# Word-table build and source lookup on the Vector engine: one-hots, PSUM layout and selection reworked

A Trainium2 kernel in raw Bass, reviewed for correctness before it was run.

## The reference

~~~python
import numpy as np
import jax
import jax.numpy as jnp
def _softmax(x, axis=-1):
    return jax.nn.softmax(x, axis=axis)
def _gelu(x):
    return jax.nn.gelu(x, approximate=True)
def _silu(x):
    return jax.nn.silu(x)
def _sigmoid(x):
    return jax.nn.sigmoid(x)
def _layernorm(x, axis=-1, eps=1e-05):
    m = jnp.mean(x, axis=axis, keepdims=True)
    v = jnp.var(x, axis=axis, keepdims=True)
    return (x - m) / jnp.sqrt(v + eps)
def _scatter_add(tgt, idx, src, axis=0):
    return tgt.at[idx].add(src)
def _segment_sum(src, seg, n):
    return jax.ops.segment_sum(src, seg, n)
kernel_name = 'mk_gnn_resnorm_d1_gnn_r32_838e1e'
def setup_inputs(seed: int=0):
    np.random.seed(seed)
    _w = jnp.asarray
    def _rec_inputs():
        import jax
        import jax.numpy as jnp
        _gk = jax.random.key(seed)
        x = -0.0008691 + 1 * jax.random.normal(jax.random.fold_in(_gk, 1), (50000, 128), jnp.float32)
        src = jax.random.randint(jax.random.fold_in(_gk, 2), (25000,), 0, 50000, jnp.int32)
        dst = jnp.minimum((50000 * jax.random.uniform(jax.random.fold_in(_gk, 3), (25000,)) ** 2.0).astype(jnp.int32), 49999)
        _o = jnp.argsort(dst, stable=True)
        src = src[_o]
        dst = dst[_o]
        edge_attr_16 = -0.000191324 + 0.999809 * jax.random.normal(jax.random.fold_in(_gk, 11), (25000, 16), jnp.float32)
        return (x, src, dst, edge_attr_16)
    x, src, dst, edge_attr_16 = _rec_inputs()
    def _L0_gnn_setup():
        import jax, jax.numpy as jnp
        import numpy as np
        N_NODES = 10000
        N_EDGES = 10000
        IN_CH = 128
        LAYER = 128
        EDGE_DIM = 16
        def _edge_conv(x, src, dst, edge_attr, W, b, denom):
            msg = jnp.concatenate([x[src], edge_attr], axis=1) @ W + b
            s = jax.ops.segment_sum(msg, dst, num_segments=x.shape[0])
            return s / denom[:, None]
        key = jax.random.key(seed)
        ks = jax.random.split(key, 12)
        def w(k, shp):
            fan_in = shp[0]
            return jax.random.normal(k, shp, dtype=jnp.float32) / jnp.sqrt(jnp.float32(fan_in))
        return {'x': jax.random.normal(ks[0], (N_NODES, IN_CH), dtype=jnp.float32), 'edge_attr': jax.random.normal(ks[1], (N_EDGES, EDGE_DIM), dtype=jnp.float32), 'edge_index': jax.random.randint(ks[2], (2, N_EDGES), 0, N_NODES, dtype=jnp.int32), 'W0': w(ks[3], (IN_CH + EDGE_DIM, LAYER)), 'b0': jnp.zeros((LAYER,), jnp.float32), 'W1': w(ks[4], (LAYER + EDGE_DIM, LAYER)), 'b1': jnp.zeros((LAYER,), jnp.float32), 'W2': w(ks[5], (2 * LAYER + EDGE_DIM, LAYER)), 'b2': jnp.zeros((LAYER,), jnp.float32), 'W3': w(ks[6], (3 * LAYER + EDGE_DIM, LAYER)), 'b3': jnp.zeros((LAYER,), jnp.float32)}
    _L0_gnn_all = _L0_gnn_setup()
    _L0_gnn_in = {k: v for k, v in _L0_gnn_all.items() if k in ('W0', 'b0', 'W1', 'b1', 'W2', 'b2', 'W3', 'b3')}
    del _L0_gnn_all
    return {'x': x, 'src': src, 'dst': dst, 'edge_attr_16': edge_attr_16, 'L0_gnn_W0': _L0_gnn_in['W0'], 'L0_gnn_b0': _L0_gnn_in['b0'], 'L0_gnn_W1': _L0_gnn_in['W1'], 'L0_gnn_b1': _L0_gnn_in['b1'], 'L0_gnn_W2': _L0_gnn_in['W2'], 'L0_gnn_b2': _L0_gnn_in['b2'], 'L0_gnn_W3': _L0_gnn_in['W3'], 'L0_gnn_b3': _L0_gnn_in['b3']}
def reference(x, src, dst, edge_attr_16, L0_gnn_W0, L0_gnn_b0, L0_gnn_W1, L0_gnn_b1, L0_gnn_W2, L0_gnn_b2, L0_gnn_W3, L0_gnn_b3):
    import jax
    import jax.numpy as jnp
    def _L0_gnn_ref(x, edge_attr, edge_index, W0, b0, W1, b1, W2, b2, W3, b3):
        import jax, jax.numpy as jnp
        import numpy as np
        N_NODES = 10000
        N_EDGES = 10000
        IN_CH = 128
        LAYER = 128
        EDGE_DIM = 16
        def _edge_conv(x, src, dst, edge_attr, W, b, denom):
            msg = jnp.concatenate([x[src], edge_attr], axis=1) @ W + b
            s = jax.ops.segment_sum(msg, dst, num_segments=x.shape[0])
            return s / denom[:, None]
        src, dst = (edge_index[0], edge_index[1])
        counts = jax.ops.segment_sum(jnp.ones((src.shape[0],), x.dtype), dst, num_segments=x.shape[0])
        denom = jnp.maximum(counts, 1.0)
        h = _edge_conv(x, src, dst, edge_attr, W0, b0, denom)
        outputs = [h]
        for W, b in ((W1, b1), (W2, b2), (W3, b3)):
            cat = jnp.concatenate(outputs, axis=1)
            z = _edge_conv(cat, src, dst, edge_attr, W, b, denom)
            outputs.append(z)
        return outputs[-1]
    edge_index = jnp.stack([src, dst])
    x = _layernorm(x + _L0_gnn_ref(x, edge_attr_16, edge_index, L0_gnn_W0, L0_gnn_b0, L0_gnn_W1, L0_gnn_b1, L0_gnn_W2, L0_gnn_b2, L0_gnn_W3, L0_gnn_b3), axis=-1)
    return x
_drawn_inputs = setup_inputs
def setup_inputs(seed=0):
    import zlib
    import numpy as np
    out = dict(_drawn_inputs(seed))
    spreads = {'L0_gnn_b0': (0.0, 0.415),
     'L0_gnn_b1': (0.0, 0.477),
     'L0_gnn_b2': (0.0, 0.525),
     'L0_gnn_b3': (0.0, 0.1)}
    factors = {}
    for name, (base, spread) in spreads.items():
        noise = np.random.default_rng([zlib.crc32(name.encode()), seed]).standard_normal(out[name].shape)
        drawn = base * np.exp(spread * noise) if base else spread * noise
        out[name] = jnp.asarray(drawn.astype(out[name].dtype))
    for name, factor in factors.items():
        out[name] = (out[name] * factor).astype(out[name].dtype)
    return out
~~~

## The kernel before

This version passed the check below.

Parts that the change does not touch are left out, as marked.

~~~python
import concourse.bass as bass
from concourse import mybir
from concourse.alu_op_type import AluOpType as ALU
from contextlib import ExitStack
P = 128
N, D, E, DE = 50000, 128, 25000, 16
T = (E + P - 1) // P
HALF = 7
BODY = 2 * HALF
IT = T // BODY
CT = 200
CG = 4
CW = CG * P
CIT = CT // (2 * CG)
NSEG = CT * P
WIN = 512
HI = (N + P - 1) // P
EW = DE + 4
EP = 3 * DE + 4
ES64 = 64
UNITS = T // HALF
EQ = 4
NQ = UNITS // EQ
WORDS = 49
FRONT, LAST = 4, 3
BLOCKS = ((0, 0), (0, 1), (0, 2), (1, 0), (1, 1), (2, 0))
EK = DE + 1
ES = len(BLOCKS) * EK
LR = 13
LCH = N // (P * LR)
LREST = N - LCH * LR * P
RING = 4
ZRING = 2
RUNITS = (0, 60, 66, 70, 76, 90, 110, 130, 160, CT)
LUNITS = (0, 60, 70, 80, 90, 110, 130, 150, 170, T)
SUNITS = (0, 24, 28, 32, 40, 60, 80, 110, 150, CT)
MUNITS = (0, 20, 24, 28, 40, 60, 88, 120, 152, T)
CUNITS = (0, 10, 12, 14, 16, 18, 20, 22, 24, UNITS)
NU = len(RUNITS) - 1
GS = 12
GN, GPK = CT // 2, 6
RB4 = 4
OHG = 6
PAYS = 2
W1 = D + PAYS
MB = 4
LROUND = (None, 2, 2, 8)
LSTAGE = (None, 7, 7)
LLAST = 4
SLOTS = 18
MARKS_AT, LOOK_AT_G, PACK_AT = 4, 11, 25
VISIT = 3
LROWS = 4
NEEDED = 32768.0
def spread_chunks(n, places):
    return [(2 * i + 1) * places // (2 * n) for i in range(n)]
ROUND_UNITS = (None, SUNITS, SUNITS, RUNITS)
LPLACE = [None] + [spread_chunks(n, u[1] // 2) for n, u in zip(LROUND[1:], ROUND_UNITS[1:])]
LNR = LROUND[1]
WRING = 6
LBASE = (None, 0, LNR + LSTAGE[1], LNR + LSTAGE[1] + LROUND[2] + LSTAGE[2])
SBASE = (None, LNR, LNR + LSTAGE[1] + LROUND[2])
LB = 10
LOOK_UNIT, EDGE_UNIT = 6, 13
SPAN = LR * P
XRUN = 16
XPIECES = -(-N // (P * XRUN))
ZROWS = 16
NZ = 2 * IT * P * ZROWS
PADROW = N + 176
SCH = T * P // 4
EARLY = 8
EPS = 1e-5
f32, bf16, f16 = mybir.dt.float32, mybir.dt.bfloat16, mybir.dt.float16
i32, u32 = mybir.dt.int32, mybir.dt.uint32
ACT = mybir.ActivationFunctionType
AX = mybir.AxisListType
# ... lines 78 to 100 left out
def gnn_kernel(nc, x, dst_t, prev_t, src_t, dst_rows, ea, wt, wr, vt, v3, part_of_block, unit_table, out):
    TB = nc.dram_tensor("part_rows", [NSEG + 1, 3 * D], f32).ap()
    TB3 = TB.rearrange("r (f c) -> (r f) c", c=D)
    XZ = nc.dram_tensor("x_and_z_of_nodes", [NZ, 2 * D], f32).ap()
    XZ2 = XZ.rearrange("r (f c) -> (r f) c", c=D)
    XZ3 = XZ.rearrange("r (f c) -> r f c", c=D)
    SEA = nc.dram_tensor("sorted_features", [T * P, DE], f32).ap()
    SLD = nc.dram_tensor("src_low_rows", [T, P], f16).ap()
    LLD = nc.dram_tensor("listed_low_rows", [T, P], f16).ap()
    SDT, SPT, SST = (nc.dram_tensor(f"sorted_{n}_t", [P * (T + 1), 1], i32).ap() for n in ("dst", "prev", "src"))
    with ExitStack() as ctx:
        sb = lambda n, s, d: ctx.enter_context(nc.sbuf_tensor(n, s, d))
        pb = lambda n: ctx.enter_context(nc.psum_tensor(n, [P, 512], f32))
        sem = lambda n: ctx.enter_context(nc.semaphore(n))
        UT = sb("UT", [P, NSEG + 2 * P], f32)
        ECS_ = sb("EC", [P, (CT + 4) * EW], f32)
        EC = ECS_[:, :]
        ECv = EC[:, 0:CT * EW].rearrange("p (c w) -> p c w", w=EW)
        OH = ECS_[:, 0:OHG * 4 * P].rearrange("p (g j w) -> p g j w", g=OHG, j=2)
        G = sb("G", [P, BODY, W1], f32)
        SX = sb("SX", [P, 6 * 4 * D], f32)
        S = SX[:, 0:BODY * P].rearrange("p (j w) -> p j w", w=P)
        listed = lambda a: SX[:, a * CT:(a + 1) * CT]
        LZ = ECS_[:, 0:4 * WRING * D].rearrange("p (j w) -> p j w", w=2 * D)
        US = SX[:, BODY * P:BODY * P + 2 * CW]
        LATE = sb("LATE", [P, CW + 3 * D + 2 * D + 3 * CT], f32)
        ET = LATE[:, 0:CW].bitcast(bf16).rearrange("p (b w) -> p b w", w=CW)
        M = LATE[:, CW:CW + 3 * D]
        WE = LATE[:, CW + 3 * D:CW + 5 * D].bitcast(bf16)
        V6 = LATE[:, CW + 5 * D:CW + 5 * D + 3 * CT].bitcast(bf16).rearrange("p (c w) -> p c w", w=6)
        FAR = US[:, 0:HALF * P].rearrange("p (j w) -> p j w", w=P)
        identx = sb("identx", [P, 2 * P], f32)
        identf = identx[:, 1:P + 1]
        WEM = sb("WEM", [P, 3], f32)
        AC = sb("AC", [P, (CT + HALF + 1) * 6], f32)
        ACv = AC[:, 0:CT * 6].rearrange("p (c w) -> p c w", w=6)
        WEF, WER = AC[:, 0:CW], AC[:, CW:2 * CW]
        ZERO = sb("ZERO", [P, CW], f32)
# ... lines 139 to 178 left out
        AREA = 8584
# ... lines 180 to 191 left out
        TABH, TABL = (listed(13).bitcast(f16)[:, w * CT:(w + 1) * CT] for w in (0, 1))
# ... lines 193 to 200 left out
        list_hi2, list_block2 = nodes, nodec[:, :].bitcast(i32)
        node_u = idx[:, 0:CT].bitcast(u32)
        area = sb("area", [P, AREA], f32)
        at = [0]
# ... lines 205 to 227 left out
            if len(shape) > 1:
                ap = ap.rearrange(f"p ({' '.join(names_)}) -> p {' '.join(names_)}", **dict(zip(names_[1:], shape[1:])))
            return ap
        RX, RZ = in_counts([1, D]), in_counts([D])
        shift, sd, rs = (in_counts([RING, LR]) for _ in range(3))
        dev, stat = in_counts([RING, 4, LR]), in_counts([RING, LR, 6])
        l2_at = [a[:, 0:T].bitcast(u32) for a in (nlo, shi)]
        SA = carve([BODY, 2 * P], bf16, 2)
        EF_START = at[0]
        EF = carve([2, EQ * HALF, DE], f32, 4)
        EB = carve([2, EQ * HALF, EP], bf16, 2)
        WEP = EF.rearrange("p b j w -> p (b j w)")[:, 0:6 * D].bitcast(bf16).rearrange("p (c w) -> p c w", w=4 * D)
        EB_END = at[0]
        LA = carve([2, HALF, P], f16, 2)
        OHW = carve([2, HALF, WORDS + 1], f16, 2)
        WI = carve([5, WORDS], i32, 4)
        WF = carve([3, WORDS], f32, 4)
        TAB = carve([2, WORDS], f16, 2)
        JUNK = LA.rearrange("p b j w -> p (b j w)")[:, 0:BODY * 2 * WORDS].rearrange("p (j w) -> p j w", w=2 * WORDS)
        ZH = ZERO[:, :].bitcast(f16)
        LOOK_AT = at[0]
        SLO = carve([2, HALF * P], f16, 2)
        OS = carve([2, HALF * P], f16, 2)
        LOOK_END = at[0]
        at[0] = LOOK_AT
        SA2 = carve([2, HALF, P], bf16, 2)
        HOT = carve([2, HALF, HALF + 1], bf16, 2)
        V32 = carve([2, HALF, HALF + 1, 6], bf16, 2)
        at[0] = LOOK_END
        ECS = carve([2 * CG, len(BLOCKS), EK], bf16, 2)
        ECR = carve([2 * CG, EK], f32, 4)
        at[0] = LOOK_AT
        SLOF = carve([10 * D + 3 * ES], f32, 4)
        WT, RB, VT = SLOF[:, 0:4 * D], SLOF[:, 4 * D:10 * D], SLOF[:, 10 * D:10 * D + 3 * ES]
        at[0] = 0
        HS3 = carve([2, CG, 4 * D], f32, 4)
        LIST_AT = at[0]
        MLO = carve([3, HALF, P], f16, 2)
        MHI = carve([3, HALF, CT], f16, 2)
        assert at[0] <= LOOK_END
        at[0] = LIST_AT
        OSL = carve([3, HALF * P], f16, 2)
        LJUNK = carve([4, CT], bf16, 2)
        assert at[0] <= LOOK_END
        at[0] = LIST_AT
        CLO = carve([2, HALF, P], bf16, 2)
        CHOT = carve([2, HALF, HALF + 1], bf16, 2)
# ... lines 275 to 277 left out
        XL = carve([RING - 1, LR * D], f32, 4)
        XLS = [XL[:, b, :] for b in range(RING - 1)] + [LATE[:, 0:LR * D]]
        ZL = carve([ZRING, LR * D], f32, 4)
# ... lines 281 to 284 left out
        SJUNK = carve([SCH], bf16, 2)
        SBELOW = carve([P], f32, 4)
        SOWN = carve([P], f32, 4)
        SEF = carve([HALF, DE], f32, 4)
        SACC = carve([T * P // SCH + 2], f32, 4)
        SPOS = carve([3, HALF], u32, 4)
        SPART = carve([4], i32, 4)
        SPAY = carve([2, HALF], i32, 4)
        DB = UT[:, 0:T * P]
        SG = [pb("segp0"), pb("segp1")]
        LP = [pb("lp0"), pb("lp1")]
        TP, XB = pb("tp"), pb("xb")
        HP = [pb("hp0"), pb("hp1")]
        PBANK = HP + SG
        TPB = [TP[:, :].bitcast(bf16)[:, b * CW:(b + 1) * CW] for b in (0, 1)]
        LPS = [LP[b][:, w * 2 * P:w * 2 * P + CT] for b in (0, 1) for w in (0, 1)]
        LOWS = G[:, :, :].rearrange("p j w -> p (j w)")[:, 0:LROWS * HALF * P // 2].bitcast(f16).rearrange("p (b w) -> p b w", w=HALF * P)
        names = (
            "ld_dst ld_prev ld_src ld_w const dve tick pool_tick  pe_tick tick_sp pool_chain "
            "flags_in flags_mm order_known ld_bc ld_sort sort_dve rank_ready sorted "
            "prep_done ut_clear zrow zfill we_ready "
            "far row_built summed "
            "e_split e_built e_mm e_added x_summed src_turned src_copied src_stored ec_ready es_hi es_rest es_mid ecs_full et_mm et_copied "
            "oh_built tab_mm tab_ready os_built look_mm looked a_built a_mm a_added list_ready "
            "p_mm p_act weights_mm weights_in sc_ready cleared "
            "places_known lows_turned lows_copied lows_stored chunks_ready mk_built mk_mm marked tb_ready lk_built lk_mm found2 c2_hot c2_built c2_mm c2_added "
            "at_ready updated final_ready z_added z_made y_var y_sd y_shift y_normed z_put "
            "ln_stat ln_sd shift_ready act_normed rest_in rest_done rest_out link_ln").split()
        s = {n: sem(n) for n in names}
        two = lambda n: [sem(f"{n}{b}") for b in (0, 1)]
        gat = [sem(f"gathered{j}") for j in range(8)]
        row_here = [None] + [[sem(f"row_here{k}_{j}") for j in range(GS // 2)] for k in (1, 2, 3)]
        ones_built, group_summed, first_added, rest_copied = ([None] + [sem(f"{n}{k}") for k in (1, 2, 3)] for n in ("ones_built", "group_summed", "first_added", "rest_copied"))
        scaled = [None] + [sem(f"scaled{k}") for k in (1, 2)]
        final_here = gat[0:WRING]
        final_base = [(32 if j % 4 < 3 else 16) * (UNITS // 2) for j in range(WRING)]
        scat = two("scattered")
        ld_lows = [sem(f"ld_lows{b}") for b in range(LROWS)]
        ld_ea, ld_lo, st_p = (two(n) for n in "ld_ea ld_lo st_p".split())
        ld_xz, st_o = ([sem(f"{n}{q}") for q in range(RING)] for n in ("ld_xz", "st_o"))
        block = ctx.enter_context(nc.Block())
        view = lambda t: t.rearrange("(g j p) c -> g p j c", p=P, j=CG)
        trows = view(TB[1:NSEG + 1, :])
        own_row = lambda b, w: UT[:, b * w:b * w + D]
        own_rows = lambda b, n, w: UT[:, b * w:(b + n) * w].rearrange("p (j w) -> p j w", w=w)[:, :, 0:D]
        own_pay = lambda q: UT[:, 0:T * W1].rearrange("p (b w) -> p b w", w=W1)[:, :, D + q]
        RBANK = SG + HP
        LN_ROWS = LCH * SPAN
# ... lines 333 to 336 left out
        ov = out[0:LN_ROWS, :].rearrange("(g p r) c -> g p (r c)", p=P, r=LR)
        one = lambda ap, g: ap[bass.ds(g, 1)]
        rows4 = lambda ap: ap.rearrange("o p j c -> (o p) j c")
        tile4 = lambda ap: ap.rearrange("p (j c) -> p j c", c=D)
        within = lambda value, most: nc.s_assert_within(value, 0, most, skip_runtime_bounds_check_because="a block or a row within its window, by the masks and the ranks it is packed from")
        def seg_steps(e):
            e.wait_ge(s["ec_ready"], 1)
            return e.value_load(counts[0:1, 0:1], min_val=1, max_val=CIT)
        def list_counts(e, which):
            e.wait_ge(s["list_ready"], 1)
            return [e.value_load(counts[0:1, c:c + 1], min_val=1, max_val=m) for c, m in which]
        UNITS_R, UNITS_L, GROUPS, PAIRS = (1, NU), (2, NU), (4, CT // 2), (5, T // 2)
        UNITS_S, GROUPS_S, UNITS_M, BLOCKS_M = (8, NU), (9, CT // 2), (10, NU), (11, T)
# ... lines 350 to 352 left out
        SCATTERS = HALF * 4 * 16
# ... lines 354 to 357 left out
        def _(e):
# ... lines 359 to 401 left out
            def load_lows(c):
                if c >= 2:
                    e.wait_ge(s["os_built"], c - 1)
                e.dma_start(SLO[:, c % 2, :], SLD[c * HALF:(c + 1) * HALF, :].rearrange("t p -> (t p)").partition_broadcast(P)).then_inc(ld_lo[c % 2], 16)
            e.wait_ge(s["src_copied"], 1)
# ... lines 407 to 421 left out
            for i in range(CIT):
                with e.If(n_fill <= i):
                    for g in (i * 2, i * 2 + 1):
                        e.dma_start(trows[g], ZERO[:, 0:3 * D].unsqueeze(1).to_broadcast([P, CG, 3 * D])).then_inc(s["zfill"], 16)
            n_s = seg_steps(e)
            def store_products(g):
# ... lines 428 to 459 left out
            nested(e, n_s, SLOTS, CIT, step)
            e.wait_ge(s["list_ready"], 1)
            e.sem_inc(s["tick_sp"], 1)
            for b in (0, 1):
# ... lines 464 to 488 left out
        def _(e):
# ... lines 490 to 506 left out
            g.memset(identx[:, :], 0.0)
            g.iota(iotap[:, :], [[0, 1]], base=0, channel_multiplier=1, allow_small_or_imprecise_dtypes=True).then_inc(s["const"], 1)
            e.wait_ge(s["const"], 2)
            g.affine_select(out=tri[:, :], in_=tri[:, :], compare_op=ALU.is_ge, fill=0.0, base=0, pattern=[[1, P]], channel_multiplier=-1)
# ... lines 511 to 630 left out
        def _(e):
# ... lines 632 to 644 left out
            e.wait_ge(s["weights_mm"], 2)
            a.copy(RB[:, 0:2 * D], HP[0][:, 0:2 * D]).then_inc(s["weights_in"], 1)
            e.wait_ge(s["weights_mm"], 3)
            a.copy(M[:, :], TP[:, 0:3 * D]).then_inc(s["weights_in"], 1)
            e.wait_ge(s["weights_mm"], 4)
            a.copy(WEF[0:ES, 0:3 * D], HP[1][0:ES, 0:3 * D]).then_inc(s["weights_in"], 1)
            e.wait_ge(s["prep_done"], 1)
            e.wait_ge(s["ut_clear"], 2)
            e.wait_ge(s["src_turned"], 1)
            a.copy(srct[:, :], HP[0][0:T // 2, 0:2 * P]).then_inc(s["src_copied"], 1)
            def row_ones(u):
                rows = S[:, (u % 2) * HALF:(u % 2 + 1) * HALF, :]
                if u >= 2:
                    e.wait_ge(s["summed"], BODY + (u - 1) * HALF)
                if u:
                    e.wait_ge(s["row_built"], 2 * u)
# ... lines 661 to 667 left out
            def x_out(u):
                for q, lo in ((0, 0), (1, FRONT)):
                    a.load(win[0:1], s0r[0:1, u * HALF + lo:u * HALF + lo + 1])
                    w = a.snap(win[0], min_val=0, max_val=T * P - 1)
                    e.wait_ge(s["summed"], BODY + u * HALF + (FRONT if q == 0 else HALF))
                    if u or q:
                        e.wait_ge(s["x_summed"], 3 * (u * 2 + q))
# ... lines 675 to 679 left out
            def clear_sums(u):
                for q in (0, 1):
                    e.dma_start(zfill[2 * clear_at.index(u) + q], ZERO[:, 0:D].unsqueeze(1).to_broadcast([P, ZROWS, D])).then_inc(s["cleared"], 16)
                    lo = (2 * clear_at.index(u) + q) * P * XRUN
                    if lo < N:
# ... lines 685 to 738 left out
            REST_AT = SBASE[1] + 2
# ... lines 740 to 769 left out
        def _(e):
# ... lines 771 to 822 left out
            def ranks(out, base, before, upto, totals):
# ... lines 824 to 829 left out
                link(v.tensor_scalar(out, out, -1.0, None, ALU.add))
            def loop_steps(total, step, at_, least):
                n = 2 * CG * P
                link(v.tensor_scalar(cf[:, 2:3], total, -0.5, float(n) / step, ALU.add, ALU.mult))
# ... lines 834 to 836 left out
            JUNKF = nlo
# ... lines 838 to 855 left out
            link(v.tensor_tensor(units(xoff)[:, :, FRONT:HALF], units(rela)[:, :, FRONT:HALF], spread(rela, FRONT, LAST), ALU.subtract))
            start = lambda j: units(xoff)[:, :, j]
            for q, js in ((0, (3, 2, 1)), (1, (6, 5))):
                word = xpack[:, q * UNITS:(q + 1) * UNITS]
# ... lines 860 to 892 left out
                    link(v.tensor_scalar(ints[:, et], of, sh, 1, ALU.logical_shift_right, ALU.bitwise_and))
                    link(v.tensor_scalar(floats[:, et], ints[:, et], k, 1.0, ALU.mult, ALU.add))
                    if sh == 1:
                        link(v.tensor_scalar(out, out, 1.0, None, ALU.add))
                    link(v.tensor_tensor(out, out, floats[:, et], ALU.mult))
            floats = nodec
            two_to_bits(bits_src[:, et], dsti[:, et])
            link(v.tensor_tensor(value[:, et], bits_src[:, et], flag[:, et], ALU.mult))
            link(v.tensor_scalar(ints[:, et], dsti[:, et], 3, 127, ALU.logical_shift_right, ALU.bitwise_and))
            link(v.tensor_copy(lod[:, et], ints[:, et]))
            link(v.tensor_scalar(ints[:, et], dsti[:, et], 10, None, ALU.logical_shift_right))
            link(v.tensor_copy(hid[:, et], ints[:, et]))
            def word_ones(c):
                b = c % 2
                if c >= 2:
                    e.wait_ge(s["tab_mm"], c - 1)
                v.tensor_tensor(LA[:, b, :, :], iotah[:, 0:P].unsqueeze(1).to_broadcast([P, HALF, P]),
                                lod[:, c * HALF:(c + 1) * HALF].unsqueeze(2).to_broadcast([P, HALF, P]), ALU.is_equal)
                k = slice(c * HALF, (c + 1) * HALF)
                spread_out = lambda t: t[:, k].unsqueeze(2).to_broadcast([P, HALF, WORDS])
                link(v.tensor_tensor(OHW[:, b, :, 0:WORDS], iota[:, 0:WORDS].unsqueeze(1).to_broadcast([P, HALF, WORDS]), spread_out(hid), ALU.is_equal))
                v.tensor_tensor(OHW[:, b, :, 0:WORDS], OHW[:, b, :, 0:WORDS], spread_out(value), ALU.mult).then_inc(s["oh_built"], 1)
            def edge_split(i):
                e.wait_ge(s["et_mm"], i * 2 + 2)
                of = ECv[:, i * 2 * CG:(i + 1) * 2 * CG, 0:EK]
                v.tensor_copy(ECS[:, :, 0:3, :], of.unsqueeze(2).to_broadcast([P, 2 * CG, 3, EK])).then_inc(s["es_hi"], 1)
                e.wait_ge(s["es_hi"], i + 1)
                v.tensor_tensor(ECR[:, :, :], of, ECS[:, :, 0, :], ALU.subtract).then_inc(s["es_rest"], 1)
                e.wait_ge(s["es_rest"], i + 1)
                v.tensor_copy(ECS[:, :, 3:5, :], ECR[:, :, :].unsqueeze(2).to_broadcast([P, 2 * CG, 2, EK])).then_inc(s["es_mid"], 1)
                e.wait_ge(s["es_mid"], i + 1)
                v.tensor_tensor(ECS[:, :, 5, :], ECR[:, :, :], ECS[:, :, 3, :], ALU.subtract).then_inc(s["ecs_full"], 1)
            for c in range(UNITS):
                word_ones(c)
            e.wait_ge(s["tab_mm"], UNITS)
            word, t1, t2, t3, t4 = (WI[:, q, :] for q in range(5))
            link(v.tensor_copy(word, TP[:, 0:WORDS]))
            def ones_in(out, of, a1, a2):
                link(v.tensor_scalar(a1, of, 1, 0x55, ALU.logical_shift_right, ALU.bitwise_and))
                link(v.tensor_tensor(a1, of, a1, ALU.subtract))
# ... lines 933 to 939 left out
            link(v.tensor_copy(word_count[:, :], t3))
            e.sem_inc(s["oh_built"], 1)
            e.wait_ge(s["tab_mm"], UNITS + 1)
            f1, f2, f3 = (WF[:, q, :] for q in range(3))
            link(v.tensor_copy(f1, TP[:, 2 * P:2 * P + WORDS]))
            link(v.tensor_tensor_scan(f2, f1, f1, 0.0, ALU.add, ALU.bypass))
            link(v.tensor_tensor(f1, f2, f1, ALU.subtract))
            link(v.tensor_tensor(f1, f1, TP[:, P:P + WORDS], ALU.add))
            link(v.tensor_tensor(f1, f1, word_count[:, :], ALU.subtract))
            link(v.tensor_scalar(f1, f1, 256.0, None, ALU.mult))
            link(v.tensor_tensor(f1, f1, word, ALU.add))
            link(v.tensor_scalar(t1, f1, 2048.0, None, ALU.add))
            link(v.tensor_scalar(t2, t1, 12, None, ALU.logical_shift_right))
            link(v.tensor_copy(f2, t2))
            link(v.tensor_scalar(TAB[:, 0, :], f2, 16.0, None, ALU.mult))
            link(v.scalar_tensor_tensor(out=f3, in0=f2, scalar=-4096.0, in1=f1, op0=ALU.mult, op1=ALU.add))
            link(v.tensor_scalar(TAB[:, 1, :], f3, 1.0 / 256.0, None, ALU.mult))
            e.sem_inc(s["tab_ready"], 1)
            link(v.tensor_scalar(ints[:, et], srci[:, et], 10, None, ALU.logical_shift_right))
            link(v.tensor_copy(his[:, et], ints[:, et]))
            def one_hot_src(c):
                b = c % 2
                e.wait_ge(ld_lo[b], 16 * (c // 2 + 1))
                if c >= 2:
                    e.wait_ge(s["look_mm"], c - 1)
                v.tensor_scalar(OS[:, b, :], SLO[:, b, :], iotap[:, 0:1], None, ALU.is_equal).then_inc(s["os_built"], 1)
            def select(c):
                e.wait_ge(s["look_mm"], c + 1)
                for j in range(HALF):
                    k = slice(c * HALF + j, c * HALF + j + 1)
                    bank, at_ = (LP, HP)[c % 2][j // FRONT], (j % FRONT) * 2 * WORDS
                    last = v.scalar_tensor_tensor(out=JUNK[:, (c % 2) * HALF + j, :], in0=iota2[:, :, :].rearrange("p q w -> p (q w)"),
                                                  scalar=his[:, k], in1=bank[:, at_:at_ + 2 * WORDS], op0=ALU.is_equal, op1=ALU.mult, accum_out=idx[:, k])
                last.then_inc(s["looked"], 1)
            one_hot_src(0)
            for c in range(UNITS):
                if c + 1 < UNITS:
                    one_hot_src(c + 1)
                select(c)
            e.wait_ge(s["looked"], UNITS)
            two_to_bits(bits_src[:, et], srci[:, et])
            link(v.tensor_scalar(ints[:, et], idx[:, et], 256.0, None, ALU.mult))
            i1, i2, i3 = dsti[:, et], list_block[:, et], bits_src[:, et]
            present = nodes[:, et]
            link(v.tensor_scalar(i1, ints[:, et], 8, None, ALU.logical_shift_right))
            link(v.tensor_copy(idx[:, et], i1))
            link(v.tensor_scalar(ints[:, et], ints[:, et], 255, None, ALU.bitwise_and))
            link(v.tensor_tensor(i1, ints[:, et], i3, ALU.bitwise_and))
            link(v.tensor_scalar(present, i1, 0.0, None, ALU.is_gt))
            link(v.tensor_scalar(i1, i3, -1.0, None, ALU.add))
            link(v.tensor_tensor(i1, ints[:, et], i1, ALU.bitwise_and))
            ones_in(i1, i1, i2, ints[:, et])
            link(v.tensor_tensor(idx[:, et], idx[:, et], i1, ALU.add))
            link(v.scalar_tensor_tensor(out=idx[:, et], in0=idx[:, et], scalar=1.0, in1=present, op0=ALU.add, op1=ALU.mult))
            v.memset(idx[:, T:CT], 0.0)
            link(v.memset(seg[:, T:CT], 0.0))
            link(v.tensor_scalar(flag[:, et], idx[:, et], 0.0, None, ALU.is_gt))
            e.sem_inc(s["flags_in"], 1)
            for w, arr in ((0, idx), (2, seg)):
                link(v.tensor_scalar(dsti[:, :], arr[:, 0:CT], 1.0 if w else 0.0, None, ALU.add))
                link(v.tensor_scalar(previ[:, :], dsti[:, :], 8, None, ALU.logical_shift_right))
# ... lines 1001 to 1018 left out
            def edge_parts(q):
# ... lines 1020 to 1024 left out
                hi_, mid, lo = (EB[:, b, :, w:w + DE] for w in (0, EW, EW + DE))
                c = slice(q * EQ * HALF, (q + 1) * EQ * HALF)
                v.tensor_copy(EB[:, b, :, DE + 1], nh[:, c])
                v.tensor_copy(EB[:, b, :, DE + 2], nl[:, c])
# ... lines 1029 to 1050 left out
            def list_build(c):
                b = c % 2
                if c >= 2:
                    e.wait_ge(s["a_mm"], c - 1)
                chunk = slice(c * HALF, (c + 1) * HALF)
                v.tensor_tensor(SA2[:, b, :, :], iotah[:, 0:P].unsqueeze(1).to_broadcast([P, HALF, P]),
# ... lines 1057 to 1059 left out
                v.tensor_tensor(V32[:, b, :, :, :], V6[:, chunk, :].unsqueeze(2).to_broadcast([P, HALF, HALF + 1, 6]),
                                HOT[:, b, :, :].unsqueeze(3).to_broadcast([P, HALF, HALF + 1, 6]), ALU.mult).then_inc(s["a_built"], 1)
            def list_add(c):
                v.load(crows[1:2], list_block[0:1, c * HALF:c * HALF + 1])
                at_ = v.snap(crows[1], min_val=0, max_val=CT * 6)
                e.wait_ge(s["a_mm"], c + 1)
                to = AC[:, bass.ds(at_, (HALF + 1) * 6)]
                link(v.tensor_tensor(to, to, HP[c % 2][:, 0:(HALF + 1) * 6], ALU.add))
# ... lines 1068 to 1148 left out
            def look_build(c):
                b = c % LROWS
                e.wait_ge(ld_lows[b], 16 * (c // LROWS + 1))
                if c >= 3:
                    e.wait_ge(s["lk_mm"], ((c - 2) * HALF + 1) // 2)
                v.tensor_scalar(OSL[:, c % 3, :], LOWS[:, b, :], iotap[:, 0:1], None, ALU.is_equal).then_inc(s["lk_built"], 1)
            def look_select(p):
                e.wait_ge(s["lk_mm"], p + 1)
# ... lines 1157 to 1191 left out
            def needed_build(c):
# ... lines 1193 to 1199 left out
                v.tensor_tensor(C48[:, b, :, :, :], V6[:, places_of(c), :].unsqueeze(2).to_broadcast([P, HALF, HALF + 1, 6]),
                                CHOT[:, b, :, :].unsqueeze(3).to_broadcast([P, HALF, HALF + 1, 6]), ALU.mult).then_inc(s["c2_built"], 1)
            def needed_add(c):
                v.load(crows[1:2], list_block2[0:1, c * HALF:c * HALF + 1])
# ... lines 1204 to 1206 left out
                if c:
                    e.wait_ge(s["c2_added"], c)
                v.tensor_tensor(to, to, LP[c % 2][:, 0:48], ALU.add).then_inc(s["c2_added"], 1)
            def lists_done():
                link(v.tensor_scalar(cnt2, cnt2, 1.0, None, ALU.max))
# ... lines 1212 to 1254 left out
            e.wait_ge(s["x_summed"], 6 * UNITS)
            e.wait_ge(s["summed"], T + BODY)
            edge_split(1)
            list_rows(((0, nlo), (2, nhi), (4, node_e)))
# ... lines 1259 to 1279 left out
            LOOKS = HALF * CUNITS[1] // 2
# ... lines 1281 to 1379 left out
            def add_first(k, g, word, n):
# ... lines 1381 to 1384 left out
                if g == 0:
                    v.tensor_copy(UT[:, 0:width], bank[:, 0:width]).then_inc(first_added[k], 1)
                else:
                    e.wait_ge(rest_copied[k], g)
                    to = UT[:, bass.ds(w, width)]
                    v.tensor_tensor(to, to, bank[:, 0:width], ALU.add).then_inc(first_added[k], 1)
                v.tensor_copy(UT[:, bass.ds(w + width, 2 * width)], bank[:, width:3 * width]).then_inc(rest_copied[k], 1)
            LAG = 4
            def round_(k, count, groups):
# ... lines 1394 to 1434 left out
            def scale_rows(k):
                w = W1 if k == 1 else D
                def unit(u):
                    for b in range(MUNITS[u], MUNITS[u + 1], MB):
                        own = own_rows(b, MB, w)
                        v.tensor_tensor(own, own, inv_l2[:, b:b + MB].unsqueeze(2).to_broadcast([P, MB, D]), ALU.mult).then_inc(scaled[k], 1)
                unit(0)
                nested(e, n_m, 1, NU, unit)
# ... lines 1443 to 1504 left out
        def _(e):
# ... lines 1506 to 1513 left out
            t.matmul(LP[1][:, 0:T], ones[:, :], flag[:, 0:T], start=True, stop=True)
            t.matmul(HP[0][:, 0:T], row0[:, :], flag[:, 0:T], start=True, stop=True).then_inc(s["flags_mm"], 1)
            e.wait_ge(s["ld_w"], 16 * 7)
            w0, w1, w2a, w2b = (WT[:, q * D:(q + 1) * D] for q in range(4))
# ... lines 1518 to 1521 left out
            t.matmul(HP[0][:, D:2 * D], w1, RB[:, 4 * D:5 * D], start=True, stop=False)
            t.matmul(HP[0][:, D:2 * D], w2a, RB[:, 5 * D:6 * D], start=False, stop=True).then_inc(s["weights_mm"], 1)
            e.wait_ge(s["weights_in"], 2)
            t.matmul(TP[:, 0:3 * D], w0, RB[:, 0:3 * D], start=True, stop=True).then_inc(s["weights_mm"], 1)
            t.matmul(HP[1][0:ES, 0:3 * D], VT[:, 0:ES], RB[:, 0:3 * D], start=True, stop=False)
            t.matmul(HP[1][0:ES, D:3 * D], VT[:, ES:2 * ES], RB[:, 3 * D:5 * D], start=False, stop=False)
            t.matmul(HP[1][0:ES, 2 * D:3 * D], VT[:, 2 * ES:3 * ES], RB[:, 5 * D:6 * D], start=False, stop=True).then_inc(s["weights_mm"], 1)
            for w in (0, 1):
                last = t.transpose(HP[0][0:T // 2, w * P:(w + 1) * P], src_low[:, w * (T // 2):(w + 1) * (T // 2)], identf)
# ... lines 1531 to 1538 left out
            def row_start(word, j):
                if j == 0:
                    return 0
                bits = 9 * (j - 1)
                return within(t.snap(t.snap(word, min_val=0, max_val=2 ** 27 - 1) >> bits & 511), (FRONT - 1) * P)
            def x_unit(u):
                t.load(xwin, xpack[0:1, u::UNITS])
                for q, lo, hi in ((0, 0, FRONT), (1, FRONT, HALF)):
                    if u:
                        e.wait_ge(s["x_summed"], 3 * (u * 2 - 1 + q))
# ... lines 1549 to 1557 left out
            def edge_chunk(c):
# ... lines 1559 to 1561 left out
                if c >= 2:
                    e.wait_ge(s["e_added"], c - 1)
                t.matmul(LP[b][:, :], ZH[:, 0:P], ZH[:, 0:CW], start=True, stop=False)
                for j in range(HALF):
                    k = block_start(ewin[0], j, ES64)
                    for w in (0, 1):
                        last = t.matmul(LP[b][:, bass.ds(k + w * ES64, EP)], SA[:, b * HALF + j, w * P:(w + 1) * P],
                                        EB[:, q % 2, (c % EQ) * HALF + j, 0:EP], start=False, stop=j == HALF - 1 and w == 1)
                last.then_inc(s["e_mm"], 1)
            def word_sums(c):
                e.wait_ge(s["oh_built"], c + 1)
                for j in range(HALF):
                    last = t.matmul(TP[:, 0:WORDS], LA[:, c % 2, j, :], OHW[:, c % 2, j, 0:WORDS], start=c + j == 0, stop=c == UNITS - 1 and j == HALF - 1)
                last.then_inc(s["tab_mm"], 1)
            def edge_turn(g):
                b = g % 2
                if b == 0:
                    e.wait_ge(s["ecs_full"], g // 2 + 1)
                e.wait_ge(s["et_copied"], g + 2)
                for j in range(CG):
                    last = t.transpose(TPB[b][0:ES, j * P:(j + 1) * P], ECS[:, b * CG + j, :, :].rearrange("p c w -> p (c w)"), ident[:, :])
                last.then_inc(s["et_mm"], 1)
            def look_up(c):
                b = c % 2
                e.wait_ge(s["os_built"], c + 1)
                if c >= 2:
                    e.wait_ge(s["looked"], c - 1)
                for j in range(HALF):
                    bank, at_ = (LP, HP)[b][j // FRONT], (j % FRONT) * 2 * WORDS
                    last = t.matmul(bank[:, at_:at_ + 2 * WORDS], OS[:, b, j * P:(j + 1) * P], TAB[:, :, :].rearrange("p q w -> p (q w)"), start=True, stop=True)
                last.then_inc(s["look_mm"], 1)
            def words_done():
                e.wait_ge(s["oh_built"], UNITS + 1)
                t.matmul(TP[:, P:P + WORDS], tri[:, :], word_count[:, :], start=True, stop=True)
                t.matmul(TP[:, 2 * P:2 * P + WORDS], ones[:, :], word_count[:, :], start=True, stop=True).then_inc(s["tab_mm"], 1)
            def list_chunk(c):
                b = c % 2
                e.wait_ge(s["a_built"], c + 1)
                if c >= 2:
                    e.wait_ge(s["a_added"], c - 1)
                for j in range(HALF):
                    last = t.matmul(HP[b][:, 0:(HALF + 1) * 6], SA2[:, b, j, :], V32[:, b, j, :, :].rearrange("p k w -> p (k w)"), start=j == 0, stop=j == HALF - 1)
                last.then_inc(s["a_mm"], 1)
            for u in range(UNITS):
                x_unit(u)
                if u < LOOK_UNIT:
                    for c in range(u * 5, min(u * 5 + 5, UNITS)):
                        word_sums(c)
                    if u == LOOK_UNIT - 1:
                        words_done()
                        e.wait_ge(s["tab_ready"], 1)
                        e.sem_inc(s["pe_tick"], 1)
                elif u < EDGE_UNIT:
# ... lines 1615 to 1626 left out
            e.wait_ge(s["e_added"], UNITS)
            e.wait_ge(s["a_added"], UNITS)
            e.sem_inc(s["pe_tick"], 1)
            def products(g):
                b = g % 2
                e.wait_ge(s["et_copied"], g + 3)
                for j in range(CG):
                    e.wait_ge(s["p_act"], g * 4 + j + 1)
                    c = slice(j * P, (j + 1) * P)
                    t.matmul(PBANK[j][:, :], ET[:, b, c], WE[:, :], start=True, stop=False)
                    t.matmul(PBANK[j][:, 0:3 * D], UT[:, (g * CG + j) * P:(g * CG + j + 1) * P], M[:, :], start=False, stop=True).then_inc(s["p_mm"], 1)
            edge_turn(0)
            edge_turn(1)
            def dst_before(dst, known):
                e.wait_ge(s["flags_in"], known)
                t.matmul(LP[0][:, 0:CT], identx[:, 0:P], dst, start=True, stop=False)
                t.matmul(LP[0][:, 1:CT], identx[:, P:2 * P], dst[:, 0:CT - 1], start=False, stop=True).then_inc(s["flags_mm"], 1)
            def first_ranks(known):
                e.wait_ge(s["flags_in"], known)
# ... lines 1646 to 1689 left out
            LOOKS = HALF * CUNITS[1] // 2
# ... lines 1691 to 1763 left out
def kernel(x, src, dst, edge_attr_16, L0_gnn_W0, L0_gnn_b0, L0_gnn_W1, L0_gnn_b1, L0_gnn_W2, L0_gnn_b2, L0_gnn_W3, L0_gnn_b3):
# ... lines 1765 to 1780 left out
    vt = np.concatenate([np.tile(v.T, (1, len(BLOCKS))) for v in we[:3]], axis=1)
    v3 = np.tile(we[3], (len(BLOCKS), 1))
# ... lines 1783 to 1789 left out
    unit_table = np.tile(table.astype(np.float32), (P, 1))
# ... lines 1791 to 1794 left out
    args = {k: nc.dram_tensor(k + "_in", v.shape, mybir.dt.from_np(v.dtype), kind="ExternalInput").ap() for k, v in arrays.items()}
    out = nc.dram_tensor("out_rows", (N, D), f32, kind="ExternalOutput").ap()
# ... lines 1797 to 1800 left out
~~~

## The change

The word one-hots are now made by one two-operation `tensor_scalar` per column, with two per-partition scalars, in place of a compare followed by a multiply. The lookup adds the high and low halves of the table in PSUM, so each edge column takes 49 words instead of 98 and a unit of seven columns fits in one bank. Selection becomes one multiply by a prebuilt word one-hot and one reduction per unit, in place of seven accumulating instructions. Double buffers and two new semaphores, `hot_words` and `words_in`, keep the stages overlapped.

~~~diff
--- before.py
+++ after.py
@@ -242,9 +242,10 @@
         OHW = carve([2, HALF, WORDS + 1], f16, 2)
         WI = carve([5, WORDS], i32, 4)
         WF = carve([3, WORDS], f32, 4)
         TAB = carve([2, WORDS], f16, 2)
-        JUNK = LA.rearrange("p b j w -> p (b j w)")[:, 0:BODY * 2 * WORDS].rearrange("p (j w) -> p j w", w=2 * WORDS)
+        PICKED = LA.rearrange("p b j w -> p (b j w)")[:, 0:2 * 2 * HALF * WORDS].bitcast(f32).rearrange("p (b j w) -> p b j w", b=2, w=WORDS)
+        WORD_HOT = OHW[:, :, :, 0:WORDS]
         ZH = ZERO[:, :].bitcast(f16)
         LOOK_AT = at[0]
         SLO = carve([2, HALF * P], f16, 2)
         OS = carve([2, HALF * P], f16, 2)
@@ -304,9 +305,9 @@
             "flags_in flags_mm order_known ld_bc ld_sort sort_dve rank_ready sorted "
             "prep_done ut_clear zrow zfill we_ready "
             "far row_built summed "
             "e_split e_built e_mm e_added x_summed src_turned src_copied src_stored ec_ready es_hi es_rest es_mid ecs_full et_mm et_copied "
-            "oh_built tab_mm tab_ready os_built look_mm looked a_built a_mm a_added list_ready "
+            "oh_built tab_mm tab_ready os_built hot_words look_mm looked words_in a_built a_mm a_added list_ready "
             "p_mm p_act weights_mm weights_in sc_ready cleared "
             "places_known lows_turned lows_copied lows_stored chunks_ready mk_built mk_mm marked tb_ready lk_built lk_mm found2 c2_hot c2_built c2_mm c2_added "
             "at_ready updated final_ready z_added z_made y_var y_sd y_shift y_normed z_put "
             "ln_stat ln_sd shift_ready act_normed rest_in rest_done rest_out link_ln").split()
@@ -907,12 +908,12 @@
                 if c >= 2:
                     e.wait_ge(s["tab_mm"], c - 1)
                 v.tensor_tensor(LA[:, b, :, :], iotah[:, 0:P].unsqueeze(1).to_broadcast([P, HALF, P]),
                                 lod[:, c * HALF:(c + 1) * HALF].unsqueeze(2).to_broadcast([P, HALF, P]), ALU.is_equal)
-                k = slice(c * HALF, (c + 1) * HALF)
-                spread_out = lambda t: t[:, k].unsqueeze(2).to_broadcast([P, HALF, WORDS])
-                link(v.tensor_tensor(OHW[:, b, :, 0:WORDS], iota[:, 0:WORDS].unsqueeze(1).to_broadcast([P, HALF, WORDS]), spread_out(hid), ALU.is_equal))
-                v.tensor_tensor(OHW[:, b, :, 0:WORDS], OHW[:, b, :, 0:WORDS], spread_out(value), ALU.mult).then_inc(s["oh_built"], 1)
+                for j in range(HALF):
+                    k = slice(c * HALF + j, c * HALF + j + 1)
+                    last = v.tensor_scalar(OHW[:, b, j, 0:WORDS], iotah[:, 0:WORDS], hid[:, k], value[:, k], ALU.is_equal, ALU.mult)
+                last.then_inc(s["oh_built"], 1)
             def edge_split(i):
                 e.wait_ge(s["et_mm"], i * 2 + 2)
                 of = ECv[:, i * 2 * CG:(i + 1) * 2 * CG, 0:EK]
                 v.tensor_copy(ECS[:, :, 0:3, :], of.unsqueeze(2).to_broadcast([P, 2 * CG, 3, EK])).then_inc(s["es_hi"], 1)
@@ -962,22 +963,33 @@
                 e.wait_ge(ld_lo[b], 16 * (c // 2 + 1))
                 if c >= 2:
                     e.wait_ge(s["look_mm"], c - 1)
                 v.tensor_scalar(OS[:, b, :], SLO[:, b, :], iotap[:, 0:1], None, ALU.is_equal).then_inc(s["os_built"], 1)
-            def select(c):
+                k = slice(c * HALF, (c + 1) * HALF)
+                if c >= 2:
+                    e.wait_ge(s["looked"], c - 1)
+                v.tensor_tensor(WORD_HOT[:, b, :, :], iotah[:, 0:WORDS].unsqueeze(1).to_broadcast([P, HALF, WORDS]),
+                                his[:, k].unsqueeze(2).to_broadcast([P, HALF, WORDS]), ALU.is_equal).then_inc(s["hot_words"], 1)
+            def pick(c):
+                b = c % 2
                 e.wait_ge(s["look_mm"], c + 1)
-                for j in range(HALF):
-                    k = slice(c * HALF + j, c * HALF + j + 1)
-                    bank, at_ = (LP, HP)[c % 2][j // FRONT], (j % FRONT) * 2 * WORDS
-                    last = v.scalar_tensor_tensor(out=JUNK[:, (c % 2) * HALF + j, :], in0=iota2[:, :, :].rearrange("p q w -> p (q w)"),
-                                                  scalar=his[:, k], in1=bank[:, at_:at_ + 2 * WORDS], op0=ALU.is_equal, op1=ALU.mult, accum_out=idx[:, k])
-                last.then_inc(s["looked"], 1)
+                e.wait_ge(s["hot_words"], c + 1)
+                if c >= 2:
+                    e.wait_ge(s["words_in"], c - 1)
+                v.tensor_tensor(PICKED[:, b, :, :], WORD_HOT[:, b, :, :],
+                                LP[b][:, 0:HALF * WORDS].rearrange("p (j w) -> p j w", w=WORDS), ALU.mult).then_inc(s["looked"], 1)
+            def gather_words(c):
+                e.wait_ge(s["looked"], c + 1)
+                v.reduce_sum(idx[:, c * HALF:(c + 1) * HALF], PICKED[:, c % 2, :, :], AX.X).then_inc(s["words_in"], 1)
             one_hot_src(0)
             for c in range(UNITS):
                 if c + 1 < UNITS:
                     one_hot_src(c + 1)
-                select(c)
-            e.wait_ge(s["looked"], UNITS)
+                pick(c)
+                if c:
+                    gather_words(c - 1)
+            gather_words(UNITS - 1)
+            e.wait_ge(s["words_in"], UNITS)
             two_to_bits(bits_src[:, et], srci[:, et])
             link(v.tensor_scalar(ints[:, et], idx[:, et], 256.0, None, ALU.mult))
             i1, i2, i3 = dsti[:, et], list_block[:, et], bits_src[:, et]
             present = nodes[:, et]
@@ -1586,10 +1598,10 @@
                 e.wait_ge(s["os_built"], c + 1)
                 if c >= 2:
                     e.wait_ge(s["looked"], c - 1)
                 for j in range(HALF):
-                    bank, at_ = (LP, HP)[b][j // FRONT], (j % FRONT) * 2 * WORDS
-                    last = t.matmul(bank[:, at_:at_ + 2 * WORDS], OS[:, b, j * P:(j + 1) * P], TAB[:, :, :].rearrange("p q w -> p (q w)"), start=True, stop=True)
+                    for q in (0, 1):
+                        last = t.matmul(LP[b][:, j * WORDS:(j + 1) * WORDS], OS[:, b, j * P:(j + 1) * P], TAB[:, q, :], start=q == 0, stop=q == 1)
                 last.then_inc(s["look_mm"], 1)
             def words_done():
                 e.wait_ge(s["oh_built"], UNITS + 1)
                 t.matmul(TP[:, P:P + WORDS], tri[:, :], word_count[:, :], start=True, stop=True)
~~~

## The check

The check is the build for the chip, then a run in the instruction-level simulator with its race detector on. The run must end, and the outputs must be finite and agree with the reference within bounds. The ways it can end:

A. it passes
B. a data race: two accesses to the same memory (SBUF, PSUM or DRAM) that nothing orders, a PSUM bank conflict among them
C. a semaphore race: a wait that different increments can meet, or an increment or clear that is not ordered with a wait and can change what the wait sees
D. deadlock or hang: instructions wait on each other for ever, whether the build finds the cycle, the simulator stops, or the run times out
E. NaN or inf turns up in an output or on the way
F. wrong values: finite, but they differ from the reference by more than the check allows
G. a read of memory that was never written or still holds another tile's data, or an access out of bounds
H. the build refuses the kernel: no space, an operand or instruction that the hardware rules do not allow, or a check of the builder such as low-precision accumulation
I. the chip stops the program with an error

## The review, before the run

**PSUM accumulation.** `LP[b][:, j * WORDS:(j + 1) * WORDS]` gives 7·49 = 343 fp32 columns, under 512. Each column group runs `start=q == 0`, then `q == 1`, before the next group starts. The Trainium skill's PSUM page says a starting matmul clears written-bits over the whole bank but leaves the data. Group j is already complete when group j+1 clears its bits, and no two groups are open at once. Safe.

**LP bank reuse.**
- `pick(c)` waits `look_mm` ≥ c+1 before it reads LP[c%2].
- `look_up(c)` waits `looked` ≥ c−1, which `pick(c-2)` supplies, before it overwrites that bank.
- HP is no longer touched here.
- The later `edge_chunk` writes LP using EB, whose `nh` and `nl` columns are filled after the lookup. Its exact wait is not shown.

**WORD_HOT on OHW.**
- The last PE reads of OHW are covered by the wait on `tab_mm` ≥ UNITS.
- `one_hot_src(c)` waits `looked` ≥ c−1 before rewriting slot c%2. `pick(c-2)` was issued two trips earlier, so the wait can be met.
- The same-engine read after write is closed by `e.wait_ge(s["hot_words"], c + 1)`.
- OHW must now live through the lookup. It lies between LA and TAB, and the old JUNK (on LA) and TAB were live then, so a new overlap is unlikely.

**PICKED on LA.** 2·2·7·49 = 1372 f16 elements become 686 fp32, exactly [2, 7, 49] and the range JUNK used. SA, EF and EB are whole numbers of words, so the start is 4-byte aligned. `pick(c)` waits `words_in` ≥ c−1, supplied by `gather_words(c-2)`. `gather_words(c)` waits `looked` ≥ c+1.

**Trips and deadlock.**
- Trip c issues `one_hot_src(c+1)`, `pick(c)`, `gather_words(c-1)`. The tail issues `gather_words(27)`.
- `words_in` ends at 28 and the final wait asks for 28. `os_built`, `hot_words` and `looked` each reach 28.
- PE at unit c needs `os_built` c+1 and `looked` c−1. Both precede `pick(c)` on DVE, so there is no cycle.
- SP's `load_lows` still follows `os_built`, incremented after SLO is read.

**word_ones.** Only the last of seven `tensor_scalar` instructions increments `oh_built`. Completion is in order on the engine, and the old `select` used the same last-only pattern. The removed `link` guarded the in-place multiply, which no longer exists. `tab_mm` ≥ c−1 still protects LA and OHW.

**Numerics.**
- TAB[0] is 16·f2 with f2 about 1563 at most, exact in f16.
- TAB[1] is f3/256 with |f3| ≤ 2048, also exact.
- Their fp32 sum is f1/256 with f1 under 2^23, so it is exact, and the later ×256 recovers f1.
- The other 48 products are zero times finite values.
- The bit values reach 128 and fit in f16. Word indices 0..48 are exact.

**Less certain places.**
- `hid[:, k]` and `value[:, k]` are now two pointer scalars of one instruction. The VectorE page requires a shared dtype, and the declarations are hidden. `hid` used to be compared with `iota` rather than `iotah`, which suggests fp32, and `value` is probably fp32 too.
- `.bitcast(f32)` widens an f16 view. Sizes and offsets divide, but no other widening cast is visible.
- Two semaphores are added. The visible list comes to about 154, and reuse such as `final_here = gat[0:WRING]` hints at thrift.
- `looked` now means "PSUM read", not "idx written". The visible consumer moved to `words_in`; a hidden waiter would be a race.
- `TAB[:, 1, :]` as a matmul operand starts at byte 98, which is element-aligned.

The place that deserves the least trust is the build legality of the new two-scalar instruction and the widened view. The synchronisation closes at every step shown.

Chances: A 77%, B 6%, C 2%, D 2%, E 1%, F 3%, G 2%, H 6%, I 1%.

Forecast: A

## The result

The version passed the check. It also gave the right result on a Trainium2 chip.

## An earlier try

An earlier version of this change failed with a data race:

~~~text
RaceCondition: Single-core race (core 0)
WRITE(area) without proper synchronization with prior op READ(area) which is DVE instruction #321, but this WRITE is only synchronized with DVE instructions through #318.
Prior Instruction I-8763 : DVE TensorTensor wait:S[hot_words]>=1 out=[dt.float32@area_set+4144:[[8584, 128], [1, 343]]] in=[dt.float16@area_set+10080:[[17168, 128], [50, 7], [1, 49]], dt.float32@lp0_set:[[512, 128], [1, 343]]] op=AluOpType.mult  update:S[looked]++1
Current Instruction I-8767 : DVE TensorTensor out=[dt.float16@area_set+10080:[[17168, 128], [50, 7], [1, 49]]] in=[dt.float16@iotah_set:[[256, 128], [0, 7], [1, 49]], dt.float32@nhi_set+14:[[200, 128], [1, 7], [0, 49]]] op=AluOpType.is_equal  update:S[hot_words]++1
~~~

From that version to this one:

~~~diff
--- before.py
+++ after.py
@@ -959,24 +959,28 @@
             link(v.tensor_scalar(ints[:, et], srci[:, et], 10, None, ALU.logical_shift_right))
             link(v.tensor_copy(his[:, et], ints[:, et]))
             def one_hot_src(c):
                 b = c % 2
                 e.wait_ge(ld_lo[b], 16 * (c // 2 + 1))
                 if c >= 2:
                     e.wait_ge(s["look_mm"], c - 1)
                 v.tensor_scalar(OS[:, b, :], SLO[:, b, :], iotap[:, 0:1], None, ALU.is_equal).then_inc(s["os_built"], 1)
                 k = slice(c * HALF, (c + 1) * HALF)
+                if c >= 2:
+                    e.wait_ge(s["looked"], c - 1)
                 v.tensor_tensor(WORD_HOT[:, b, :, :], iotah[:, 0:WORDS].unsqueeze(1).to_broadcast([P, HALF, WORDS]),
                                 his[:, k].unsqueeze(2).to_broadcast([P, HALF, WORDS]), ALU.is_equal).then_inc(s["hot_words"], 1)
             def pick(c):
                 b = c % 2
                 e.wait_ge(s["look_mm"], c + 1)
                 e.wait_ge(s["hot_words"], c + 1)
+                if c >= 2:
+                    e.wait_ge(s["words_in"], c - 1)
                 v.tensor_tensor(PICKED[:, b, :, :], WORD_HOT[:, b, :, :],
                                 LP[b][:, 0:HALF * WORDS].rearrange("p (j w) -> p j w", w=WORDS), ALU.mult).then_inc(s["looked"], 1)
             def gather_words(c):
                 e.wait_ge(s["looked"], c + 1)
                 v.reduce_sum(idx[:, c * HALF:(c + 1) * HALF], PICKED[:, c % 2, :, :], AX.X).then_inc(s["words_in"], 1)
             one_hot_src(0)
             for c in range(UNITS):
                 if c + 1 < UNITS:
                     one_hot_src(c + 1)
~~~

## Which parts matter

Each of these was run through the same check:

- the change without its part at lines 911 to 914 (from `k = slice(c * HALF, (c + 1) * HALF)`) of the kernel before: passed the check
- the change without its part at lines 1590 to 1591 (from `bank, at_ = (LP, HP)[b][j // FRONT], (j % FRONT) * 2 * WORDS`) of the kernel before: failed with a data race ("PsumBankConflict: PSUM bank conflict (core 0): PE WRITE(lp1) and the earlier DVE READ(lp1) both use PSUM bank 3, partitions 0-31, and nothing orders them: the earlier instruction is DVE instruction #324 and engine PE is only synchronized with DVE instructions through #322. Two engines may not access one 2048-byte PSUM bank within the same 32-partition quadrant at the same time, reads included and whether or not their bytes overlap (here partitions 0-127 on DVE and 0-127 on PE): the bank is one single-ported RAM per partition and the hardware does not arb")

## Why

**The word one-hot slot.** `pick(c-2)` reads `WORD_HOT[:, c%2]`, and `one_hot_src(c)` writes the same slot again. Both are Vector instructions. The line that orders them is `e.wait_ge(s["looked"], c - 1)` in front of the write.

The earlier try decides this place. It differed by two waits, this one among them, and failed here. The message identifies the trips. The reader has `wait:S[hot_words]>=1`, so it is `pick(0)`. The writer takes `nhi_set+14`, columns 14 to 20 of `his`, so it is `one_hot_src(2)`.

The instruction numbers agree. Counting back from `pick(0)` at #321, and giving waits no number, the one-hots of units 0 and 1 are #317 to #320. The last Vector instruction with a wait behind it was #318, the word one-hot of unit 0, through `hot_words` ≥ 1. Queue order alone did not satisfy the detector.

**The picked products.** `gather_words(c-2)` reads `PICKED[:, c%2]`, and `pick(c)` overwrites it. The second added wait, `e.wait_ge(s["words_in"], c - 1)`, orders them.

No run above removes this wait alone, but the same count points to the need. With only the first wait, `gather_words(0)` would be #325, between `pick(1)` (#324) and `pick(2)`. By `pick(2)` the waits would reach #324, through `looked` ≥ 2 in `one_hot_src(3)`. That this would be reported is not run.

**The PSUM banks.** `look_up(c)` waits `looked` ≥ c−1, so the latest pick known to be finished is `pick(c-2)`. That is enough because unit c now writes only `LP[c%2]`.

The run that kept the old layout decides this. There `(LP, HP)[b][j // FRONT]` sends an even unit's columns 4 to 6 into `LP[1]`. Nothing then keeps `look_up(2)` from writing `LP[1]` while `pick(1)` reads it. The message fits: the Vector read is #324, which the count gives to `pick(1)`, and PE is synchronised through #322, the source one-hot of unit 2, through `os_built` ≥ 3. The compact bank and the new selection belong together.

**Read after write.** `pick(c)` waits `look_mm` ≥ c+1 and `hot_words` ≥ c+1. `gather_words(c)` waits `looked` ≥ c+1. The final wait asks `words_in` for UNITS = 28, which 28 calls supply, before `idx` is used. Dropping any of these is not run.

**The shared areas.** The earlier try's message places PICKED at fp32 offset 4144 and the word one-hots at f16 offset 10080, which is fp32 5040. LA takes 896 fp32 words from 4144, exactly up to 5040. PICKED takes 686 of them, so the two areas do not meet. The message also shows `his` as fp32.

**The numbers.** Each bank column adds 16·f2 and f3/256. The first is a multiple of 16 below 32768, and the second has |f3| ≤ 2048, so both fit f16 exactly. Their sum needs at most 23 bits. The passing run agrees with this but does not isolate it.

**The word-table part.** The version without the new `word_ones` also passed, so the pass does not depend on that part.

The evidence does not settle which of the read-after-write waits are individually needed. It also does not show how later users of these banks and areas are ordered in the lines left out; only the clean pass and the chip result speak for those.

## On a chip

A simulator pass leaves real timing open, but here the version also gave the right result on a Trainium2 chip. That result does not prove the two added waits necessary on silicon: the Trainium skill's VectorE page measures stale same-engine reads after writes, while nothing shown measures the write after a read that the earlier try was stopped for.

## The review in hindsight

The forecast was right. The deciding steps were the "WORD_HOT on OHW" and "PICKED on LA" entries, which paired each slot's reader with the wait before its next writer. Those are the two waits that the earlier try lacked. The build doubts about the two-scalar instruction and the widened view did not come true.

One flaw and one omission are real. The review says "`pick(c-2)` was issued two trips earlier". `one_hot_src(c)` is called in trip c−1, so `pick(c-2)` is only one trip earlier, and only a `gather_words` and the source one-hot can stand between it and the rewrite. The wait can still be met, but no other wait shown covers that read before the rewrite, so it should have been called load-bearing.

The "LP bank reuse" entry rightly found the new banks safe with `looked` ≥ c−1 but did not say why that bound now needs the new layout. Evaluating the removed expression for b = 0 and j = 4 gives `LP[1]`. That is the bank of the odd unit's pick, which the wait does not cover. The run with the old layout failed there.

## What to carry to other kernels

When a fused instruction is split into stages that pass data through double-buffered scratch, give each buffer both a wait for the data and a wait before its slot is rewritten, even when reader and writer share one engine; the earlier try failed for want of the second kind. When consumers move to a new PSUM layout, evaluate the producer's bank expression for every column and both parities, and check that the existing wait covers each bank it names. A part that only works together with another must change with it, as the run with the old bank layout shows.
